# A change to a kernel

A Trainium2 kernel in raw Bass. Each change is traced through the code before it is run; then its result is given, and at the end why.

## The inputs

From the reference program:

~~~python
kernel_name = 'mk_hybrid_d1_jaxref_r8_e1bbb4'
~~~

The reference program's inputs, by name, type and shape:

~~~text
L0_attn_a_x: float32 [4, 512, 128]
L0_attn_a_Wq: float32 [128, 128]
L0_attn_a_bq: float32 [128]
L0_attn_a_Wk: float32 [128, 128]
L0_attn_a_bk: float32 [128]
L0_attn_a_Wv: float32 [128, 128]
L0_attn_a_bv: float32 [128]
L0_attn_a_Wo: float32 [128, 128]
L0_attn_a_bo: float32 [128]
L0_attn_b_Wqkv_w: float32 [3072, 128]
L0_attn_b_Wqkv_b: float32 [3072]
L0_attn_b_Wo_w: float32 [128, 1024]
L0_attn_b_Wo_b: float32 [128]
L0_attn_b_ghost: float32 [16]
L0_ffn_W_r: float32 [128, 128]
L0_ffn_W_k: float32 [128, 128]
L0_ffn_W_v: float32 [128, 128]
L0_ffn_mu_r: float32 [128]
L0_ffn_mu_k: float32 [128]
~~~

## The kernel

This version passes the check below. Parts that the changes do not touch are left out, as marked.

~~~python
from contextlib import ExitStack
import concourse.bass as bass
from concourse import mybir
F32 = mybir.dt.float32
F32R = mybir.dt.float32r
BF16 = mybir.dt.bfloat16
ALU = mybir.AluOpType
ACT = mybir.ActivationFunctionType
AX_X = mybir.AxisListType.X
P = 128
B = 4
S = 512
TILES = S // P
EPS = 1e-5
HEADS = 16
HD_A = P // HEADS
GROUP = 4
GROUPS = HEADS // GROUP
BLK = GROUP * HD_A
SCALE_A = HD_A ** -0.5
M_ROWS = 3 * BLK
HD_B = 64
PAIRS = HEADS // 2
SCALE_B = HD_B ** -0.5
CAUSAL = TILES * (TILES + 1) // 2 * P
ROW_AT = [P * i * (i + 1) // 2 for i in range(TILES + 1)]
COL_AT = [sum((TILES - k) * P for k in range(n)) for n in range(TILES + 1)]
UNITS = [(0,), (1,), (2, 3)]
def nth(b, per, n):
# ... lines 30 to 40 stand in the diff
    batch(B - 1, True, True, False)
    batch(B, True, False, False)
class Chip:
    def __init__(self, nc, ctx):
        self.nc, self.ctx = nc, ctx
    def sb(self, name, shape, dt=F32):
        return self.ctx.enter_context(self.nc.sbuf_tensor(name, shape, dt))
    def sems(self, *names):
        return [self.ctx.enter_context(self.nc.semaphore(n)) for n in names]
def memory(c):
    c.ps = c.ctx.enter_context(c.nc.psum_tensor("ps", [P, 8, 512], F32))
    c.x_res = c.sb("x_res", [P, B * TILES, P])
# ... lines 53 to 78 left out
    c.wr = c.sb("wr", [P, P])
    c.wk = c.sb("wk", [P, P])
    c.wv = c.sb("wv", [P, P])
    c.mu = c.sb("mu", [P, 2])
# ... lines 83 to 87 left out
    c.xn_hi = c.sb("xn_hi", [P, S], F32R)
    c.xn_lo = c.sb("xn_lo", [P, S], F32R)
    c.v_a = c.sb("v_a", [P, TILES, HEADS, BLK])
    c.q_stack = c.sb("q_stack", [P, GROUPS, S], F32R)
    c.k_group = c.sb("k_group", [P, S], F32R)
    c.stack = c.sb("stack", [P, 8, S], F32R)
    c.neg_max = c.sb("neg_max", [P, GROUP, TILES])
    c.max_cols = c.sb("max_cols", [P, TILES, BLK // 2, 2])
    c.probs = c.sb("probs", [P, 8, TILES * S])
    c.o_sb = c.sb("o_sb", [P, S])
# ... lines 98 to 103 stand in the diff
    c.sum_b = c.sb("sum_b", [P, HEADS, TILES])
    c.den_b = c.sb("den_b", [P, 2, TILES])
    c.inv_b = c.sb("inv_b", [P, 2, TILES])
    c.inv_wide = c.sb("inv_wide", [P, TILES, 2, HD_B])
    c.inv_chan = c.sb("inv_chan", [P, S])
def semaphores(c):
    c.first_loaded, c.ka_loaded, c.qa_loaded, c.va_loaded, c.x_loaded, c.boa_loaded, c.woa_loaded = c.sems(
        "first_loaded", "ka_loaded", "qa_loaded", "va_loaded", "x_loaded", "boa_loaded", "woa_loaded")
    c.wb_loaded, c.later_loaded, c.out_stored = c.sems("wb_loaded", "later_loaded", "out_stored")
    c.w_hi, c.w_lo, c.set_const, c.wb_scaled, c.wb_high, c.wb_low = c.sems(
        "w_hi", "w_lo", "set_const", "wb_scaled", "wb_high", "wb_low")
    c.ln_stats, c.ln_mean, c.ln_eps, c.ln_rstd, c.ln_xn, c.ln_turned = c.sems(
        "ln_stats", "ln_mean", "ln_eps", "ln_rstd", "ln_xn", "ln_turned")
    c.xn_hi_ok, c.xn_lo_ok, c.x_bias = c.sems(
        "xn_hi_ok", "xn_lo_ok", "x_bias")
    c.va_ps, c.va_ok, c.ka_ps, c.ka_hi, c.ka_lo, c.km_dve, c.km_act = c.sems(
        "va_ps", "va_ok", "ka_ps", "ka_hi", "ka_lo", "km_dve", "km_act")
    c.qa_ps, c.qa_hi, c.qa_lo, c.n_ps, c.n_max, c.m_hi = c.sems(
        "qa_ps", "qa_hi", "qa_lo", "n_ps", "n_max", "m_hi")
    c.m_lo, c.m_turned, c.m_set, c.t_ps, c.t_exp, c.oa_ps = c.sems(
        "m_lo", "m_turned", "m_set", "t_ps", "t_exp", "oa_ps")
    c.oa_sb, c.oa_turned, c.oa_inv, c.oa_tok, c.at_turned, c.at_sb = c.sems(
        "oa_sb", "oa_turned", "oa_inv", "oa_tok", "at_turned", "at_sb")
    c.woa_ps, c.a_added = c.sems(
        "woa_ps", "a_added")
    c.vb_ps, c.vb_ok, c.qb_ps, c.qb_hi, c.qb_lo, c.kb_ps = c.sems(
        "vb_ps", "vb_ok", "qb_ps", "qb_hi", "qb_lo", "kb_ps")
    c.kb_hi, c.kb_lo, c.s_ps, c.s_max, c.s_exp, c.xp_ps = c.sems(
        "kb_hi", "kb_lo", "s_ps", "s_max", "s_exp", "xp_ps")
    c.xp_act, c.xp_dve, c.den_ok, c.inv_ok, c.wide_ok, c.inv_turned = c.sems(
# ... lines 134 to 140 stand in the diff
        "r_tanh", "k_relu", "kact_ok", "v_ps", "gated_ok", "f_added")
def setup(c, d):
    raw = c.probs[:].rearrange("p s n -> p (s n)")
# ... lines 144 to 147 left out
    with c.nc.Block() as block:
        @block.sync
        def _(sp):
            sp.dma_start(c.x_res[:, 0:TILES, :], d["x"][0].rearrange("(t p) d -> p t d", p=P))\
              .then_inc(c.first_loaded, 16)
            sp.dma_start(raw_ka, d["wka"]).then_inc(c.ka_loaded, 16)
            sp.dma_start(raw_qa, d["wqa"]).then_inc(c.qa_loaded, 16)
            sp.dma_start(raw_va, d["wva"]).then_inc(c.va_loaded, 16)
            for b in range(1, B):
                sp.dma_start(c.x_res[:, b * TILES:(b + 1) * TILES, :],
                             d["x"][b].rearrange("(t p) d -> p t d", p=P)).then_inc(c.x_loaded, 16)
        @block.scalar
        def _(act):
            for dst, src in ((c.ident[:], d["ident"]), (c.bka[:], d["bka"]), (c.head_mask[:], d["head_mask"]),
                             (c.bqa[:], d["bqa"]), (c.bva[:], d["bva"].partition_broadcast(P))):
                act.dma_start(dst, src).then_inc(c.first_loaded, 16)
            act.dma_start(c.boa[:], d["boa"].partition_broadcast(P)).then_inc(c.boa_loaded, 16)
            act.dma_start(c.woa[:], d["woa"]).then_inc(c.woa_loaded, 16)
            act.wait_ge(c.first_loaded, 6 * 16)
        @block.vector
        def _(dve):
            n = 0
            for hi, lo, w, loaded in ((c.wka_hi[:], c.wka_lo[:], raw_ka, c.ka_loaded),
                                      (c.wqa_hi[:], c.wqa_lo[:], raw_qa, c.qa_loaded),
                                      (c.wva_hi[:], c.wva_lo[:], raw_va, c.va_loaded)):
                dve.wait_ge(loaded, 16)
                dve.tensor_copy(hi, w).then_inc(c.w_hi, 1)
                n += 1
                dve.wait_ge(c.w_hi, n)
                dve.tensor_tensor(lo, w, hi.bitcast(F32), ALU.subtract).then_inc(c.w_lo, 1)
        @block.gpsimd
        def _(pool):
# ... lines 180 to 188 stand in the diff
    for dst, src in ((c.v_b[:].rearrange("p t n -> p (t n)")[:, 0:3 * HEADS * HD_B], d["wb"]),
                     (c.causal[:], d["causal"]), (c.bqkb[:], d["bqkb"])):
        sp.dma_start(dst, src).then_inc(c.wb_loaded, 16)
    for dst, src in ((c.wr[:], d["wr"]), (c.wk[:], d["wk"]), (c.wv[:], d["wv"]), (c.mu[:], d["mu"]),
# ... lines 193 to 195 left out
        sp.dma_start(dst, src).then_inc(c.later_loaded, 16)
        n += 16
    sp.wait_ge(c.later_loaded, n)
def split_later_weights(c, pool):
    raw = c.v_b[:].rearrange("p t n -> p (t n)")
    n_q = HEADS * HD_B
    pool.wait_ge(c.wb_loaded, 3 * 16)
    pool.tensor_scalar(raw[:, 0:n_q], raw[:, 0:n_q], SCALE_B, None, ALU.mult).then_inc(c.wb_scaled, 1)
    pool.tensor_scalar(c.bqkb[:, 0, :], c.bqkb[:, 0, :], SCALE_B, None, ALU.mult).then_inc(c.wb_scaled, 1)
# ... lines 205 to 207 left out
    for n in range(3):
# ... lines 209 to 211 left out
        pool.tensor_tensor(c.wb_lo[:, w], raw[:, w], c.wb_hi[:, w].bitcast(F32), ALU.subtract)\
            .then_inc(c.wb_low, 1)
def ln_statistics(c, dve, l, b):
    k = l * B + b
    for t in range(TILES):
        dve.bn_stats(c.stats[:, t, :], c.x_res[:, bass.ds(b * TILES + t, 1), :]
                     .rearrange("p a d -> p (a d)")).then_inc(c.ln_stats, 1)
    dve.wait_ge(c.ln_eps, k)
    dve.wait_ge(c.ln_stats, nth(k, TILES, TILES))
    dve.memset(c.ln_carry[:], 0.0)
    for t in range(TILES):
        dve.bn_aggr(c.mean_var[:, t, :], c.stats[:, t, :]).then_inc(c.ln_mean, 1)
def ln_normalise(c, dve, l, b):
    k = l * B + b
    dve.wait_ge(c.ln_rstd, k + 1)
    dve.wait_ge(c.ln_turned, k)
    for t in range(TILES):
        dve.tensor_scalar(c.xn[:, t, :], c.x_res[:, bass.ds(b * TILES + t, 1), :]
                          .rearrange("p a d -> p (a d)"), c.mean_var[:, t, 0:1], c.rstd[:, t:t + 1],
                          ALU.subtract, ALU.mult).then_inc(c.ln_xn, 1)
def ln_pool(c, pool, l, b):
    k = l * B + b
    pool.wait_ge(c.ln_mean, nth(k, TILES, TILES))
    pool.tensor_tensor(c.var_eps[:], c.mean_var[:, :, 1], c.eps[:], ALU.add).then_inc(c.ln_eps, 1)
    pool.wait_ge(c.ln_eps, k + 1)
    pool.wait_ge(c.ln_xn, nth(k, TILES, 0))
    pool.tensor_tensor(c.rstd[:], c.var_eps[:], c.minus_half[:], ALU.pow).then_inc(c.ln_rstd, 1)
def ln_tensor(c, pe, l, b, bank):
    k = l * B + b
    for t in range(TILES):
        pe.wait_ge(c.ln_xn, nth(k, TILES, t + 1))
        mm = pe.transpose(c.ps[:, bank, t * P:(t + 1) * P], c.xn[:, t, :], c.ident[:])
    mm.then_inc(c.ln_turned, 1)
# ... lines 245 to 249 left out
def add_bias(c, pool, l, b, bias):
    pool.wait_ge(c.ln_xn, nth(l * B + b, TILES, TILES))
# ... lines 252 to 257 stand in the diff
    HALVES = HEADS * 2
    def k_stack(g, j):
        return c.stack[:, GROUP * (g % 2) + j, :]
    def q_stack(g):
# ... lines 262 to 268 stand in the diff
            def project_k(b, g):
                three_passes(pe, ps[:, 7, :], (c.wka_hi[:, g % GROUPS, :], c.wka_lo[:, g % GROUPS, :]), (c.xn_hi[:], c.xn_lo[:]))\
# ... lines 271 to 275 left out
            def project_values(b):
                pe.wait_ge(c.qa_lo, nth(b, GROUPS, 3))
                for t in range(TILES):
                    tok = slice(t * P, (t + 1) * P)
                    mm = three_passes(pe, ps[:, 7, tok], (c.xn_hi[:, tok], c.xn_lo[:, tok]),
                                      (c.wva_hi[:], c.wva_lo[:]))
                mm.then_inc(c.va_ps, 1)
# ... lines 283 to 294 left out
            def turn_maxima(b, g):
                pe.wait_ge(c.m_lo, nth(b, GROUPS, g + 1))
                for qt in range(TILES):
                    mm = pe.transpose(ps[0:BLK, 7, qt * P:(qt + 1) * P],
                                      c.max_cols[:, qt, :, :].rearrange("p a b -> p (a b)"), c.ident[:])
                mm.then_inc(c.m_turned, 1)
            def scores_turned(b, g, i):
# ... lines 302 to 307 left out
                mm = pe.matmul(ps[:, 2 + 2 * (half % 2) + kt % 2, :], k_stack(g, j)[:, kt * P:(kt + 1) * P],
                               q_stack(g), start=True, stop=True)
                if kt % 2 == 1:
                    mm.then_inc(c.t_ps, 1)
            def times_values(b, g, kt):
# ... lines 313 to 316 left out
                for j in range(GROUP):
                    mm = pe.matmul(ps[BLK * j:BLK * (j + 1), 6, :], c.v_a[:, kt, (GROUP * g + j) % HEADS, :],
                                   probs(g, j)[:, kt * S:(kt + 1) * S], start=(kt == 0), stop=(kt == TILES - 1))
                if kt == TILES - 1:
                    mm.then_inc(c.oa_ps, 1)
            def turn_output(b, g):
                pe.wait_ge(c.oa_sb, nth(b, GROUPS, g + 1))
                for qt in range(TILES):
                    mm = pe.transpose(ps[:, 7, qt * P:(qt + 1) * P], c.o_sb[:, qt * P:(qt + 1) * P], c.ident[:])
                mm.then_inc(c.oa_turned, 1)
            def turn_batch(b):
                pe.wait_ge(c.oa_tok, nth(b, GROUPS, 0))
                for t in range(TILES):
                    mm = pe.transpose(ps[:, 7, t * P:(t + 1) * P], c.a_tok[:, t, :], c.ident[:])
                mm.then_inc(c.at_turned, 1)
            def output_product(b):
                pe.wait_ge(c.at_sb, nth(b, 1, 0))
                for t in range(TILES):
                    mm = pe.matmul(ps[:, 7, t * P:(t + 1) * P], c.a_chan[:, t * P:(t + 1) * P], c.woa[:],
                                   start=True, stop=True)
                mm.then_inc(c.woa_ps, 1)
            def step(b, s, prev, own, more):
# ... lines 339 to 345 left out
                for i in range(16):
# ... lines 347 to 350 left out
                    if i == maxima_at:
# ... lines 352 to 355 left out
                        else:
                            pe.wait_ge(c.qa_lo, nth(b, GROUPS, s + 1))
                            if s == 3:
                                pe.wait_ge(c.a_added, nth(b, 1, 0))
# ... lines 360 to 363 left out
                    if own and more and s == 3 and i == 4:
                        pe.wait_ge(c.m_set, nth(b, GROUPS, s))
                        ln_tensor(c, pe, 0, b + 1, 7)
                    if i == output_at:
                        if own and more and s == 3:
# ... lines 369 to 379 left out
                        project_q(b, s + 1)
                    if (own if s >= 2 else prev) and i in VALUES_AT:
# ... lines 382 to 387 stand in the diff
                        turn_batch(b)
                if prev and not own and s == 2:
                    output_product(b)
            ln_tensor(c, pe, 0, 0, 7)
            pe.wait_ge(c.xn_lo_ok, 1)
            project_k(-1, 4)
            project_q(-1, 4)
            pe.wait_ge(c.woa_loaded, 16)
# ... lines 396 to 402 stand in the diff
                rows = slice(BLK, 2 * BLK)
                dve.wait_ge(c.ka_hi, nth(b, GROUPS, g + 1))
                dve.scalar_tensor_tensor(out=c.k_group[rows, :], in0=ps[rows, 7, :], scalar=c.bka[rows, g % GROUPS:g % GROUPS + 1],
                                         in1=c.k_group[rows, :].bitcast(F32), op0=ALU.add, op1=ALU.subtract)\
                   .then_inc(c.ka_lo, 1)
            def q_low(b, g):
                rows = slice(2 * BLK, 3 * BLK)
                dve.wait_ge(c.qa_hi, nth(b, GROUPS, g + 1))
                dve.scalar_tensor_tensor(out=q_stack(g)[rows, :], in0=ps[rows, 7, :],
                                         scalar=c.bqa[rows, g % GROUPS:g % GROUPS + 1], in1=q_stack(g)[rows, :].bitcast(F32),
                                         op0=ALU.add, op1=ALU.subtract).then_inc(c.qa_lo, 1)
            def mask_keys(b, g):
                dve.wait_ge(c.ka_lo, nth(b, GROUPS, g + 1))
                dve.wait_ge(c.t_ps, nth(b, HALVES, 8 * (g - 2) + 2))
                dve.tensor_scalar(k_stack(g, 0), c.k_group[:].bitcast(F32), c.head_mask[:, 0:1], None,
                                  ALU.mult).then_inc(c.km_dve, 1)
# ... lines 419 to 426 left out
            def split_maxima(b, g):
# ... lines 428 to 432 left out
                dve.tensor_tensor(c.max_cols[:, :, 0:GROUP, 1], nm, c.max_cols[:, :, 0:GROUP, 0],
                                  ALU.subtract).then_inc(c.m_lo, 1)
            def divide(b, g):
                at = BLK * (g % GROUPS)
                o = ps[:, 7, :].rearrange("p (t j d) -> p t j d", t=TILES, j=GROUP)
                dve.wait_ge(c.oa_turned, nth(b, GROUPS, g + 1))
                dve.reciprocal(c.inv_a[:], o[:, :, :, HD_A]).then_inc(c.oa_inv, 1)
                dve.wait_ge(c.oa_inv, nth(b, GROUPS, g + 1))
                if g == 0:
                    dve.wait_ge(c.at_turned, nth(b, 1, 0))
                dve.tensor_tensor(c.a_tok[:, :, at:at + BLK].rearrange("p t (j d) -> p t j d", j=GROUP),
                                  o[:, :, :, 0:HD_A],
                                  c.inv_a[:].rearrange("p t (j a) -> p t j a", a=1)
                                  .broadcast_to([P, TILES, GROUP, HD_A]), ALU.mult).then_inc(c.oa_tok, 1)
            def keep_values(b):
                dve.wait_ge(c.va_ps, nth(b, 1, 1))
                dve.wait_ge(c.oa_ps, nth(b, GROUPS, 0))
                dve.tensor_tensor(c.v_a[:, :, :, 0:HD_A],
                                  ps[:, 7, :].rearrange("p (t h d) -> p t h d", t=TILES, h=HEADS),
                                  c.bva[:].rearrange("p (a h d) -> p a h d", a=1, h=HEADS)
                                  .broadcast_to([P, TILES, HEADS, HD_A]), ALU.add).then_inc(c.va_ok, 1)
            def add_output(b):
                dve.wait_ge(c.woa_ps, nth(b, 1, 0))
                dve.wait_ge(c.x_bias, nth(b, 1, 0))
                x_b = c.x_res[:, bass.ds((b - 1) * TILES, TILES), :]
                dve.tensor_tensor(x_b, ps[:, 7, :].rearrange("p (t d) -> p t d", t=TILES), x_b, ALU.add)\
                   .then_inc(c.a_added, 1)
            def input_low(b):
                dve.wait_ge(c.xn_hi_ok, b + 1)
                dve.tensor_tensor(c.xn_lo[:], ps[:, 7, :], c.xn_hi[:].bitcast(F32), ALU.subtract)\
                   .then_inc(c.xn_lo_ok, 1)
            ln_statistics(c, dve, 0, 0)
            ln_normalise(c, dve, 0, 0)
            input_low(0)
            k_low(-1, 4)
            mask_keys(-1, 4)
            q_low(-1, 4)
# ... lines 470 to 477 stand in the diff
                    following = s < 3 or more
                    for i in range(16):
                        maximum(b, s, i)
                        if i == (7 if s == 3 else 5) and (prev or s == 3):
                            divide(b, s - 3)
                        if i == (11 if s == 3 else 8) and following:
                            k_low(b, s + 1)
                        if s < 3 and i == 14:
                            q_low(b, s + 1)
                            mask_keys(b, s + 1)
                        if prev and s == 3 and i == 0:
                            add_output(b)
                        if more and s == 2 and i == 13:
                            ln_statistics(c, dve, 0, b + 1)
                        if more and s == 3 and i == 1:
                            ln_normalise(c, dve, 0, b + 1)
                        if more and s == 3 and i == 5:
                            input_low(b + 1)
                    if more and s == 3:
                        q_low(b, s + 1)
                        mask_keys(b, s + 1)
# ... lines 499 to 505 stand in the diff
                act.wait_ge(c.ka_ps, nth(b, GROUPS, g + 1))
                act.wait_ge(c.km_dve, nth(b, GROUPS, g))
# ... lines 508 to 517 left out
            def mask_keys(b, g, j):
                act.wait_ge(c.ka_lo, nth(b, GROUPS, g + 1))
                act.wait_ge(c.t_ps, nth(b, HALVES, 8 * (g - 2) + 2 * j + 2))
                act.activation(k_stack(g, j), c.k_group[:].bitcast(F32), ACT.Copy, scale=c.head_mask[:, j:j + 1])\
                   .then_inc(c.km_act, 1)
            def set_maxima(b, g):
                act.wait_ge(c.m_turned, nth(b, GROUPS, g + 1))
                act.activation(c.q_stack[M_ROWS:P, g % GROUPS, :], ps[0:BLK, 7, :], ACT.Copy).then_inc(c.m_set, 1)
            def exponentials(b, g, n):
# ... lines 527 to 530 left out
                at = 2 + 2 * (half % 2)
                col = 2 * (n % 2) * S
                act.activation(probs(g, n // 2)[:, col:col + 2 * S].rearrange("p (k n) -> p k n", k=2),
                               ps[:, at:at + 2, :], ACT.Exp, scale=SCALE_A).then_inc(c.t_exp, 1)
            def keep_output(b, g):
                act.wait_ge(c.oa_ps, nth(b, GROUPS, g + 1))
                act.wait_ge(c.oa_turned, nth(b, GROUPS, g))
                act.activation(c.o_sb[:], ps[:, 6, :], ACT.Copy).then_inc(c.oa_sb, 1)
            def keep_turned(b):
                act.wait_ge(c.at_turned, nth(b, 1, 0))
                act.activation(c.a_chan[:], ps[:, 7, :], ACT.Copy).then_inc(c.at_sb, 1)
            def input_high(b):
                act.wait_ge(c.ln_turned, b + 1)
                act.wait_ge(c.qa_ps, nth(b, GROUPS, 0))
                act.wait_ge(c.va_ps, nth(b, 1, 0))
                act.activation(c.xn_hi[:], ps[:, 7, :], ACT.Copy).then_inc(c.xn_hi_ok, 1)
            input_high(0)
            k_high(-1, 4)
            q_high(-1, 4)
            mask_keys(-1, 4, 1)
            def batch(b, prev, own, more):
                for s in range(GROUPS if own else GROUPS - 1):
                    following = own and (s < 3 or more)
                    before = own if s >= 2 else prev
                    last = own if s >= 1 else prev
                    if before:
                        exponentials(b, s - 2, 6)
                    if last:
                        set_maxima(b, s - 1)
                    if before:
                        exponentials(b, s - 2, 7)
                    for n in range(6):
                        if own and n < 2:
# ... lines 564 to 569 stand in the diff
                            k_high(b, s + 1)
                        if following and n == (5 if s == 3 else 3):
                            q_high(b, s + 1)
                    if prev and s == 2:
                        keep_turned(b)
                    if following:
# ... lines 576 to 582 stand in the diff
        @block.gpsimd
        def _(pool):
            ln_pool(c, pool, 0, 0)
            pool.wait_ge(c.boa_loaded, 16)
# ... lines 587 to 599 stand in the diff
    def p_at(p, a):
        at = (2 * (p % 2) + a) * CAUSAL
        return flat[:, at:at + CAUSAL]
    def pt_at(p, a):
        at = (4 + 2 * (p % 2) + a) * CAUSAL
        return flat[:, at:at + CAUSAL]
    def out_at(p):
        at = 8 * CAUSAL + (p % PAIRS) * S
        return flat[:, at:at + S]
# ... lines 609 to 619 left out
    with nc.Block() as block:
        @block.tensor
        def _(pe):
# ... lines 623 to 626 left out
            def scores(b, p, i):
# ... lines 628 to 638 left out
                for a in range(2):
                    mm = pe.matmul(ps[:, 2 * (i % 2) + a, i * P:w], c.ident_bf[:], c.causal_bf[:],
                                   start=False, stop=True)
                mm.then_inc(c.s_ps, 1)
            def turn(b, p, a, u):
                if u == 0:
                    pe.wait_ge(c.s_exp, nth(b, 2 * SCORES, 8 * p + 7 + a))
                if a == 0 and u < 2:
                    if p in VALUE_STEPS:
                        pe.wait_ge(c.vb_ok, nth(b, 2 * TILES, values_before_step(p + 1) - 1 + u))
                    if p == 2:
                        pe.wait_ge(c.b_added, nth(b, TILES, u - 1))
# ... lines 651 to 657 left out
                for kt in UNITS[u]:
                    for qt in range(kt, TILES):
                        at = ROW_AT[qt] + kt * P
                        mm = pe.transpose(ps[:, unit_bank(a, u), col:col + P], p_at(p, a)[:, at:at + P], c.ident[:])
                        col += P
                mm.then_inc(c.xp_ps, 1)
            def turn_reciprocals(b, p):
                pe.wait_ge(c.inv_sb, nth(b, PAIRS, p))
                pe.wait_ge(c.wide_ok, nth(b, PAIRS, p + 1))
                for qt in range(TILES):
                    mm = pe.transpose(ps[:, 7, qt * P:(qt + 1) * P],
                                      c.inv_wide[:, qt, :, :].rearrange("p a d -> p (a d)"), c.ident[:])
                mm.then_inc(c.inv_turned, 1)
            def times_values(b, p, kt):
# ... lines 672 to 677 left out
                for a in range(2):
                    h = (2 * p + a) % HEADS
                    mm = pe.matmul(ps[HD_B * a:HD_B * (a + 1), 6, kt * P:S], c.v_b[:, kt, h * HD_B:(h + 1) * HD_B],
                                   pt_at(p, a)[:, COL_AT[kt]:COL_AT[kt] + w],
                                   start=(kt == 0), stop=(kt == TILES - 1))
                if kt == TILES - 1:
                    mm.then_inc(c.ob_ps, 1)
            def project_values(b, p, n):
# ... lines 686 to 689 left out
                three_passes(pe, ps[:, 4 + n % 2, :], (c.xn_hi[:, tok], c.xn_lo[:, tok]),
                             (c.wb_hi[:, col:col + S], c.wb_lo[:, col:col + S])).then_inc(c.vb_ps, 1)
            def output_product(b, t, own):
# ... lines 693 to 696 left out
                else:
                    pe.wait_ge(c.b_added, nth(b, TILES, t - 5))
                for p in range(PAIRS):
                    mm = pe.matmul(ps[:, 4 + t % 2, 0:P], out_at(p)[:, t * P:(t + 1) * P],
                                   c.wob[:, p, :], start=(p == 0), stop=(p == PAIRS - 1))
                mm.then_inc(c.wob_ps, 1)
            def step(b, p, prev, own, more):
# ... lines 704 to 714 left out
                if ahead:
                    ln_tensor(c, pe, 2, b + 1, 7)
# ... lines 717 to 727 left out
                    project(p + 1, 1, 7, c.kb_ps)
# ... lines 729 to 734 stand in the diff
                    turn(b, p - 1, 1, 0)
# ... lines 736 to 754 left out
                    turn_reciprocals(b, p - 2)
# ... lines 756 to 761 stand in the diff
            ln_tensor(c, pe, 2, 0, 7)
            pe.wait_ge(c.xn_lo_ok, B + 1)
            project(PAIRS, 0, 7, c.qb_ps)
            pe.wait_ge(c.qb_lo, 1)
            project(PAIRS, 1, 7, c.kb_ps)
# ... lines 767 to 773 stand in the diff
                dve.wait_ge(hi_ready, nth(b, PAIRS, p + 1))
                dve.scalar_tensor_tensor(out=part(p, 2 * which + 1), in0=ps[:, 7, :],
                                         scalar=c.bqkb[:, which, p % PAIRS:p % PAIRS + 1], in1=part(p, 2 * which).bitcast(F32),
                                         op0=ALU.add, op1=ALU.subtract).then_inc(done, 1)
            def maxima(b, p, i):
                n = TILES * p + i
                at = 2 * (i % 2)
# ... lines 781 to 783 left out
                dve.tensor_reduce(c.neg_max_b[:, 2 * p:2 * p + 2, i], ps[:, at:at + 2, 0:(i + 1) * P], AX_X,
# ... lines 785 to 790 left out
            def reciprocals(b, p):
# ... lines 792 to 794 left out
                dve.tensor_tensor(c.den_b[:], c.sum_b[:, heads, :],
                                  c.ghost[:, heads].rearrange("p (a b) -> p a b", b=1)
                                  .broadcast_to([P, 2, TILES]), ALU.add).then_inc(c.den_ok, 1)
                dve.wait_ge(c.den_ok, nth(b, PAIRS, p + 1))
                dve.reciprocal(c.inv_b[:], c.den_b[:]).then_inc(c.inv_ok, 1)
            def finish(b, p):
# ... lines 801 to 804 left out
                dve.tensor_tensor(out_at(p), ps[:, 6, :], c.inv_chan[:], ALU.mult).then_inc(c.ob_sb, 1)
            def keep_values(b, n):
# ... lines 807 to 809 left out
                dve.tensor_tensor(c.v_b[:, kt, half * S:(half + 1) * S], ps[:, 4 + n % 2, :],
                                  c.bvb[:, half * S:(half + 1) * S], ALU.add).then_inc(c.vb_ok, 1)
            def add_output(b, t):
                dve.wait_ge(c.wob_ps, nth(b, TILES, t - 3))
                dve.wait_ge(c.x_bias, B + b)
                x_t = c.x_res[:, bass.ds((b - 1) * TILES + t, 1), :].rearrange("p a d -> p (a d)")
                dve.tensor_tensor(x_t, ps[:, 4 + t % 2, 0:P], x_t, ALU.add).then_inc(c.b_added, 1)
            def input_low(b):
                dve.wait_ge(c.xn_hi_ok, B + b + 1)
                dve.tensor_tensor(c.xn_lo[:], ps[:, 7, :], c.xn_hi[:].bitcast(F32), ALU.subtract)\
                   .then_inc(c.xn_lo_ok, 1)
            def step(b, p, prev, own, more):
# ... lines 822 to 855 left out
                if more and p + 2 == PAIRS:
                    ln_normalise(c, dve, 2, b + 1)
# ... lines 858 to 863 stand in the diff
            ln_statistics(c, dve, 2, 0)
            ln_normalise(c, dve, 2, 0)
            input_low(0)
# ... lines 867 to 875 stand in the diff
                act.wait_ge(ps_ready, nth(b, PAIRS, p + 1))
# ... lines 877 to 890 left out
            def copy_turned(b, p, a):
                act.wait_ge(c.xp_ps, nth(b, 3 * HEADS, 6 * p + 3 * a + 1))
                act.wait_ge(c.ob_ps, nth(b, PAIRS, p - 1))
                act.activation(pt_at(p, a)[:, 0:S], ps[:, unit_bank(a, 0), :], ACT.Copy).then_inc(c.xp_act, 1)
            def reciprocal_rows(b, p):
                act.wait_ge(c.inv_turned, nth(b, PAIRS, p + 1))
                act.wait_ge(c.ob_sb, nth(b, PAIRS, p))
                act.activation(c.inv_chan[:], ps[:, 7, :], ACT.Copy).then_inc(c.inv_sb, 1)
            def input_high(b):
                act.wait_ge(c.ln_turned, 2 * B + b + 1)
                act.wait_ge(c.vb_ps, nth(b, 2 * TILES, 0))
                act.wait_ge(c.kb_ps, nth(b, PAIRS, 0))
                act.activation(c.xn_hi[:], ps[:, 7, :], ACT.Copy).then_inc(c.xn_hi_ok, 1)
            def step(b, p, prev, own, more):
# ... lines 905 to 907 left out
                ahead = more and p + 1 == PAIRS
# ... lines 909 to 912 left out
                if ahead:
                    input_high(b + 1)
                if turns:
                    copy_turned(b, p - 1, 0)
                if own:
                    exponentials(b, p, 1)
                if following:
                    high(b, p + 1, 1, c.kb_ps, c.kb_hi)
# ... lines 921 to 930 left out
                if own:
# ... lines 932 to 944 stand in the diff
                pool.wait_ge(c.inv_ok, nth(b, PAIRS, p + 1))
                pool.wait_ge(c.inv_turned, nth(b, PAIRS, p))
                pool.tensor_tensor(c.inv_wide[:], c.inv_b[:].rearrange("p a (t d) -> p t a d", d=1)
                                   .broadcast_to([P, TILES, 2, HD_B]),
                                   c.zero[:].rearrange("p (a b d) -> p a b d", a=1, b=1)
                                   .broadcast_to([P, TILES, 2, HD_B]), ALU.add).then_inc(c.wide_ok, 1)
            ln_pool(c, pool, 2, 0)
            add_bias(c, pool, 2, 0, c.bob)
# ... lines 953 to 958 stand in the diff
                            ln_pool(c, pool, 2, b + 1)
# ... lines 960 to 1069 stand in the diff
        memory(c)
# ... lines 1071 to 1079 stand in the diff
    from concourse.bass_utils import run_bass_kernel_spmd
    a = {k: np.asarray(v) for k, v in inputs.items()}
# ... lines 1082 to 1088 left out
    block, at = rows // BLK, rows % BLK
    head_mask = np.stack([np.where(block < 3, at // HD_A == j, at // 2 == j) for j in range(GROUP)], axis=1)
# ... lines 1091 to 1114 left out
~~~

## The check

Each version is built for the chip and then run in the instruction-level simulator with its race detector on. The run must end, and the outputs must be finite and agree with the reference within bounds. A version can fail by a data race, a semaphore race, a deadlock, NaN or inf, wrong values, a read of memory that it has not written, or a refusal by the build. The simulator fills memory that was never written with NaN and refuses most reads of bytes that still belong to an earlier tile.

## Change 1, to the kernel above

~~~diff
--- before.py
+++ after.py
@@ -30,11 +30,6 @@
     count = b * per + n
     return max(count, 0) if isinstance(b, int) else count
 def each_batch(engine, batch):
-    batch(0, False, True)
-    with engine.Fori(1, B) as b:
-        batch(b, True, True)
-    batch(B, True, False)
-def each_batch_ahead(engine, batch):
     batch(0, False, True, True)
     with engine.Fori(1, B - 1) as b:
         batch(b, True, True, True)
@@ -98,6 +93,7 @@
     c.inv_a = c.sb("inv_a", [P, TILES, GROUP])
     c.a_tok = c.sb("a_tok", [P, TILES, P])
     c.a_chan = c.sb("a_chan", [P, S])
+    c.xt = c.sb("xt", [P, S + 1])
     c.causal = c.sb("causal", [P, P])
     c.v_b = c.sb("v_b", [P, TILES, HEADS * HD_B])
     c.neg_max_b = c.sb("neg_max_b", [P, HEADS, TILES])
@@ -134,7 +130,6 @@
         "xp_act", "xp_dve", "den_ok", "inv_ok", "wide_ok", "inv_turned")
     c.inv_sb, c.ob_ps, c.ob_sb, c.wob_ps, c.b_added = c.sems(
         "inv_sb", "ob_ps", "ob_sb", "wob_ps", "b_added")
-    (c.xt_zero,) = c.sems("xt_zero")
     c.xt_ok, c.dx_ok, c.xr_ok, c.xk_ok, c.r_ps, c.k_ps = c.sems(
         "xt_ok", "dx_ok", "xr_ok", "xk_ok", "r_ps", "k_ps")
     c.r_tanh, c.k_relu, c.kact_ok, c.v_ps, c.gated_ok, c.f_added = c.sems(
@@ -180,9 +175,10 @@
             pool.memset(c.minus_half[:], -0.5).then_inc(c.set_const, 1)
             pool.memset(c.eps[:], EPS).then_inc(c.set_const, 1)
             pool.memset(c.zero[:], 0.0).then_inc(c.set_const, 1)
+            pool.memset(c.xt[:, 0:1], 0.0).then_inc(c.set_const, 1)
             pool.memset(c.max_cols[:], 0.0).then_inc(c.set_const, 1)
             pool.memset(c.v_a[:], 0.0).then_inc(c.set_const, 1)
-            pool.wait_ge(c.set_const, 5)
+            pool.wait_ge(c.set_const, 6)
             pool.memset(c.v_a[:, :, :, HD_A:HD_A + 1], 1.0).then_inc(c.set_const, 1)
 def later_loads(c, sp, d):
     n = 0
@@ -252,6 +248,123 @@
     x_b = c.x_res[:, bass.ds(b * TILES, TILES), :]
     pool.tensor_tensor(x_b, x_b, bias[:].rearrange("p (a d) -> p a d", a=1).broadcast_to([P, TILES, P]),
                        ALU.add).then_inc(c.x_bias, 1)
+class Mixing:
+    def __init__(self, c, f):
+        self.c, self.f, self.l = c, f, 2 * f + 1
+        if f == 0:
+            flat = c.v_b[:].rearrange("p t n -> p (t n)")
+            at = [n * S for n in range(7)]
+        else:
+            flat = c.probs[:].rearrange("p s n -> p (s n)")
+            at = [n * S for n in range(4)] + [8 * CAUSAL + (PAIRS + n) * S for n in range(3)]
+        self.dx, self.xr, self.xk, self.gated, self.relu_k, self.k_act, self.tanh_r = \
+            [flat[:, n:n + S] for n in at]
+    def norm_and_value(self, pe, b, prev=True, own=True):
+        c, ps, k = self.c, self.c.ps, self.f * B + b
+        if own:
+            pe.wait_ge(c.r_tanh, k)
+            ln_tensor(c, pe, self.l, b, 0)
+        if prev:
+            pe.wait_ge(c.kact_ok, k)
+            for t in range(TILES):
+                mm = pe.matmul(ps[:, 1, t * P:(t + 1) * P], self.k_act[:, t * P:(t + 1) * P], c.wv[:],
+                               start=True, stop=True)
+            mm.then_inc(c.v_ps, 1)
+    def key_and_receptance(self, pe, b):
+        c, ps, k = self.c, self.c.ps, self.f * B + b
+        pe.wait_ge(c.gated_ok, k)
+        pe.wait_ge(c.xk_ok, k + 1)
+        pe.matmul(ps[:, 1, :], c.wk[:], self.xk, start=True, stop=True).then_inc(c.k_ps, 1)
+        pe.wait_ge(c.xr_ok, k + 1)
+        pe.wait_ge(c.xt_ok, k + 1)
+        for t in range(TILES):
+            mm = pe.matmul(ps[:, 0, t * P:(t + 1) * P], self.xr[:, t * P:(t + 1) * P], c.wr[:],
+                           start=True, stop=True)
+        mm.then_inc(c.r_ps, 1)
+    def statistics(self, dve, b):
+        if self.f == 0:
+            dve.wait_ge(self.c.a_added, b + 1)
+        else:
+            dve.wait_ge(self.c.b_added, TILES * (b + 1))
+        ln_statistics(self.c, dve, self.l, b)
+    def vector(self, dve, b, prev=True, own=True, more=True):
+        c, ps, k = self.c, self.c.ps, self.f * B + b
+        xt, dx, gated = c.xt, self.dx, self.gated
+        if own:
+            ln_normalise(c, dve, self.l, b)
+        if more:
+            self.statistics(dve, b + 1)
+        if own:
+            dve.wait_ge(c.xt_ok, k + 1)
+            dve.wait_ge(c.xr_ok, k)
+            dve.tensor_tensor(dx, xt[:, 1:S + 1], xt[:, 0:S], ALU.subtract).then_inc(c.dx_ok, 1)
+        if prev:
+            dve.wait_ge(c.r_tanh, k)
+            dve.wait_ge(c.v_ps, k)
+            dve.wait_ge(c.f_added, k - 1)
+            dve.scalar_tensor_tensor(out=gated, in0=self.tanh_r, scalar=1.0, in1=ps[:, 1, :],
+                                     op0=ALU.add, op1=ALU.mult).then_inc(c.gated_ok, 1)
+        if own:
+            dve.wait_ge(c.dx_ok, k + 1)
+            dve.wait_ge(c.k_ps, k)
+            dve.scalar_tensor_tensor(out=self.xk, in0=dx, scalar=c.mu[:, 1:2], in1=xt[:, 0:S],
+                                     op0=ALU.mult, op1=ALU.add).then_inc(c.xk_ok, 1)
+            dve.wait_ge(c.r_ps, k)
+            dve.scalar_tensor_tensor(out=self.xr, in0=dx, scalar=c.mu[:, 0:1], in1=xt[:, 0:S],
+                                     op0=ALU.mult, op1=ALU.add).then_inc(c.xr_ok, 1)
+        if prev:
+            dve.wait_ge(c.gated_ok, k)
+            x_b = c.x_res[:, (b - 1) * TILES:b * TILES, :]
+            dve.scalar_tensor_tensor(out=x_b, in0=gated.rearrange("p (t d) -> p t d", t=TILES),
+                                     scalar=0.5, in1=x_b, op0=ALU.mult, op1=ALU.add).then_inc(c.f_added, 1)
+    def keep_input(self, act, b):
+        c, ps, k = self.c, self.c.ps, self.f * B + b
+        act.wait_ge(c.ln_turned, self.l * B + b + 1)
+        act.wait_ge(c.xr_ok, k)
+        act.activation(c.xt[:, 1:S + 1], ps[:, 0, :], ACT.Copy).then_inc(c.xt_ok, 1)
+    def activations(self, act, b):
+        c, ps, k = self.c, self.c.ps, self.f * B + b
+        act.wait_ge(c.k_ps, k + 1)
+        act.wait_ge(c.kact_ok, k)
+        act.activation(self.relu_k, ps[:, 1, :], ACT.Relu).then_inc(c.k_relu, 1)
+        act.wait_ge(c.k_relu, k + 1)
+        act.wait_ge(c.v_ps, k)
+        act.activation(self.k_act, self.relu_k, ACT.Square).then_inc(c.kact_ok, 1)
+        act.wait_ge(c.r_ps, k + 1)
+        act.wait_ge(c.gated_ok, k)
+        act.activation(self.tanh_r, ps[:, 0, :], ACT.Tanh, scale=0.5).then_inc(c.r_tanh, 1)
+    def pool(self, pool, b):
+        ln_pool(self.c, pool, self.l, b)
+    def store(self, sp, out, batches):
+        for b in batches:
+            sp.wait_ge(self.c.f_added, self.f * B + b + 1)
+            sp.dma_start(out[b].rearrange("(t p) d -> p t d", p=P),
+                         self.c.x_res[:, b * TILES:(b + 1) * TILES, :]).then_inc(self.c.out_stored, 16)
+def last_mixing(c, f, out):
+    mix, last = Mixing(c, f), B - 1
+    with c.nc.Block() as block:
+        @block.tensor
+        def _(pe):
+            mix.norm_and_value(pe, last)
+            mix.key_and_receptance(pe, last)
+            mix.norm_and_value(pe, B, own=False)
+        @block.vector
+        def _(dve):
+            mix.statistics(dve, last)
+            mix.vector(dve, last, more=False)
+            mix.vector(dve, B, own=False, more=False)
+        @block.scalar
+        def _(act):
+            mix.keep_input(act, last)
+            mix.activations(act, last)
+        @block.gpsimd
+        def _(pool):
+            mix.pool(pool, last)
+        if out is not None:
+            @block.sync
+            def _(sp):
+                mix.store(sp, out, (B - 2, B - 1))
+                sp.wait_ge(c.out_stored, B * 16)
 def attention_a(c, d):
     nc, ps = c.nc, c.ps
     MAXIMA = HEADS * TILES
@@ -262,7 +375,9 @@
         return c.q_stack[:, g % GROUPS, :]
     def probs(g, j):
         return c.probs[:, GROUP * (g % 2) + j, :]
+    mix = Mixing(c, 0)
     VALUES_AT = (5, 8, 12, 15)
+    MIX_AT = (6, 11)
     with nc.Block() as block:
         @block.tensor
         def _(pe):
@@ -382,6 +497,10 @@
                         times_values(b, s - 2, VALUES_AT.index(i))
                     if own and s == 1 and i == 15:
                         project_values(b)
+                    if not own and i == MIX_AT[0]:
+                        mix.norm_and_value(pe, s, prev=s > 0)
+                    if not own and i == MIX_AT[1]:
+                        mix.key_and_receptance(pe, s)
                     if prev and s == 2 and i == 15:
                         if own:
                             pe.wait_ge(c.qa_lo, nth(b, GROUPS, 4))
@@ -396,7 +515,7 @@
             def batch(b, prev, own, more):
                 for s in range(GROUPS if own else GROUPS - 1):
                     step(b, s, prev, own, more)
-            each_batch_ahead(pe, batch)
+            each_batch(pe, batch)
         @block.vector
         def _(dve):
             def k_low(b, g):
@@ -470,8 +589,10 @@
             dve.wait_ge(c.x_loaded, (B - 1) * 16)
             def batch(b, prev, own, more):
                 if not own:
-                    for g in (-3, -2, -1):
-                        divide(b, g)
+                    mix.statistics(dve, 0)
+                    for s in range(3):
+                        divide(b, s - 3)
+                        mix.vector(dve, s, prev=s > 0, more=s < 2)
                     add_output(b)
                     return
                 for s in range(GROUPS):
@@ -499,7 +620,7 @@
                     split_maxima(b, s)
                     if s == 1:
                         keep_values(b)
-            each_batch_ahead(dve, batch)
+            each_batch(dve, batch)
         @block.scalar
         def _(act):
             def k_high(b, g):
@@ -564,6 +685,10 @@
                             mask_keys(b, s, n + 2)
                         if last:
                             exponentials(b, s - 1, n)
+                        if not own and n == 1:
+                            mix.keep_input(act, s)
+                        if not own and n == 4:
+                            mix.activations(act, s)
                         if following and s == 3 and n == 0:
                             input_high(b + 1)
                         if following and n == (3 if s == 3 else 1):
@@ -576,7 +701,7 @@
                         mask_keys(b, s + 1, 1)
                     if before:
                         keep_output(b, s - 2)
-            each_batch_ahead(act, batch)
+            each_batch(act, batch)
         @block.sync
         def _(sp):
             later_loads(c, sp, d)
@@ -587,13 +712,17 @@
             add_bias(c, pool, 0, 0, c.boa)
             split_later_weights(c, pool)
             def batch(b, prev, own, more):
+                if not own:
+                    for s in range(3):
+                        mix.pool(pool, s)
                 if more:
                     ln_pool(c, pool, 0, b + 1)
                     add_bias(c, pool, 0, b + 1, c.boa)
-            each_batch_ahead(pool, batch)
-def attention_b(c):
+            each_batch(pool, batch)
+def attention_b(c, out):
     nc, ps = c.nc, c.ps
     SCORES = PAIRS * TILES
+    mix = Mixing(c, 1)
     flat = c.probs[:].rearrange("p s n -> p (s n)")
     def part(p, which):
         return c.stack[:, 4 * (p % 2) + which, :]
@@ -729,6 +858,8 @@
                 if ahead:
                     pe.wait_ge(c.xn_lo_ok, B + b + 2)
                     project(p + 1, 0, 7, c.qb_ps)
+                if not own:
+                    mix.norm_and_value(pe, p, prev=p > 0)
                 if own:
                     scores(b, p, 2)
                 if turns:
@@ -756,6 +887,8 @@
                 if own and p in VALUE_STEPS:
                     for n in (0, 1):
                         project_values(b, p, values_before_step(p) + n)
+                if not own:
+                    mix.key_and_receptance(pe, p)
                 if prev and p == 2:
                     for t in range(TILES):
                         output_product(b, t, own)
@@ -767,7 +900,7 @@
             def batch(b, prev, own, more):
                 for p in range(PAIRS if own else 3):
                     step(b, p, prev, own, more)
-            each_batch_ahead(pe, batch)
+            each_batch(pe, batch)
         @block.vector
         def _(dve):
             def low(b, p, which, hi_ready, done):
@@ -858,6 +991,8 @@
                 if own and p in VALUE_STEPS:
                     for n in (0, 1):
                         keep_values(b, values_before_step(p) + n)
+                if not own:
+                    mix.vector(dve, p, prev=p > 0, more=p < 2)
                 if prev and p == 2:
                     for t in range(TILES):
                         add_output(b, t)
@@ -867,9 +1002,11 @@
             low(-1, PAIRS, 0, c.qb_hi, c.qb_lo)
             low(-1, PAIRS, 1, c.kb_hi, c.kb_lo)
             def batch(b, prev, own, more):
+                if not own:
+                    mix.statistics(dve, 0)
                 for p in range(PAIRS if own else 3):
                     step(b, p, prev, own, more)
-            each_batch_ahead(dve, batch)
+            each_batch(dve, batch)
         @block.scalar
         def _(act):
             def high(b, p, which, ps_ready, done):
@@ -932,13 +1069,19 @@
                     exponentials(b, p, 3)
                 if ahead:
                     reciprocal_rows(b, p - 2)
+                if not own:
+                    mix.keep_input(act, p)
+                    mix.activations(act, p)
             input_high(0)
             high(-1, PAIRS, 0, c.qb_ps, c.qb_hi)
             high(-1, PAIRS, 1, c.kb_ps, c.kb_hi)
             def batch(b, prev, own, more):
-                for p in range(PAIRS if own else 2):
+                for p in range(PAIRS if own else 3):
                     step(b, p, prev, own, more)
-            each_batch_ahead(act, batch)
+            each_batch(act, batch)
+        @block.sync
+        def _(sp):
+            mix.store(sp, out, (0, 1))
         @block.gpsimd
         def _(pool):
             def widen(b, p):
@@ -953,6 +1096,9 @@
             def batch(b, prev, own, more):
                 if prev:
                     widen(b, -1)
+                if not own:
+                    for p in range(3):
+                        mix.pool(pool, p)
                 if own:
                     for p in range(PAIRS - 1):
                         if more and p == PAIRS - 3:
@@ -960,110 +1106,7 @@
                         widen(b, p)
                 if more:
                     add_bias(c, pool, 2, b + 1, c.bob)
-            each_batch_ahead(pool, batch)
-def channel_mixing(c, f, out):
-    nc, ps = c.nc, c.ps
-    l = 2 * f + 1
-    xt, dx, xr, xk, relu_k, k_act, tanh_r, gated = [c.probs[:, n // 2, S * 2 * (n % 2):S * 2 * (n % 2) + S + 1]
-                                                    for n in range(8)]
-    dx, xr, xk, relu_k, k_act, tanh_r, gated = [tile[:, 0:S] for tile in (dx, xr, xk, relu_k, k_act, tanh_r, gated)]
-    with nc.Block() as block:
-        @block.tensor
-        def _(pe):
-            def batch(b, prev, own, more):
-                k = f * B + b
-                if own:
-                    pe.wait_ge(c.xt_ok, k)
-                    ln_tensor(c, pe, l, b, 0)
-                if prev:
-                    pe.wait_ge(c.kact_ok, k)
-                    pe.wait_ge(c.xk_ok, k)
-                    for t in range(TILES):
-                        mm = pe.matmul(ps[:, 3, t * P:(t + 1) * P], k_act[:, t * P:(t + 1) * P], c.wv[:],
-                                       start=True, stop=True)
-                    mm.then_inc(c.v_ps, 1)
-                if own:
-                    pe.wait_ge(c.xk_ok, k + 1)
-                    pe.wait_ge(c.k_relu, k)
-                    pe.matmul(ps[:, 2, :], c.wk[:], xk, start=True, stop=True).then_inc(c.k_ps, 1)
-                    pe.wait_ge(c.xr_ok, k + 1)
-                    pe.wait_ge(c.r_tanh, k)
-                    for t in range(TILES):
-                        mm = pe.matmul(ps[:, 1, t * P:(t + 1) * P], xr[:, t * P:(t + 1) * P], c.wr[:],
-                                       start=True, stop=True)
-                    mm.then_inc(c.r_ps, 1)
-            each_batch_ahead(pe, batch)
-        @block.vector
-        def _(dve):
-            dve.memset(xt[:, 0:1], 0.0).then_inc(c.xt_zero, 1)
-            dve.wait_ge(c.xt_zero, f + 1)
-            ln_statistics(c, dve, l, 0)
-            def batch(b, prev, own, more):
-                k = f * B + b
-                if own:
-                    ln_normalise(c, dve, l, b)
-                if more:
-                    ln_statistics(c, dve, l, b + 1)
-                if own:
-                    dve.wait_ge(c.xt_ok, k + 1)
-                    dve.tensor_tensor(dx, xt[:, 1:S + 1], xt[:, 0:S], ALU.subtract).then_inc(c.dx_ok, 1)
-                if prev:
-                    dve.wait_ge(c.r_tanh, k)
-                    dve.wait_ge(c.v_ps, k)
-                    if own:
-                        dve.wait_ge(c.ln_xn, nth(l * B + b, TILES, TILES))
-                    else:
-                        dve.wait_ge(c.f_added, k - 1)
-                    dve.scalar_tensor_tensor(out=gated, in0=tanh_r, scalar=1.0, in1=ps[:, 3, :],
-                                             op0=ALU.add, op1=ALU.mult).then_inc(c.gated_ok, 1)
-                if own:
-                    dve.wait_ge(c.dx_ok, k + 1)
-                    dve.wait_ge(c.k_ps, k)
-                    dve.scalar_tensor_tensor(out=xk, in0=dx, scalar=c.mu[:, 1:2], in1=xt[:, 0:S],
-                                             op0=ALU.mult, op1=ALU.add).then_inc(c.xk_ok, 1)
-                    dve.wait_ge(c.r_ps, k)
-                    dve.scalar_tensor_tensor(out=xr, in0=dx, scalar=c.mu[:, 0:1], in1=xt[:, 0:S],
-                                             op0=ALU.mult, op1=ALU.add).then_inc(c.xr_ok, 1)
-                if prev:
-                    dve.wait_ge(c.gated_ok, k)
-                    x_b = c.x_res[:, bass.ds((b - 1) * TILES, TILES), :]
-                    dve.scalar_tensor_tensor(out=x_b, in0=gated.rearrange("p (t d) -> p t d", t=TILES),
-                                             scalar=0.5, in1=x_b, op0=ALU.mult, op1=ALU.add).then_inc(c.f_added, 1)
-            each_batch_ahead(dve, batch)
-        @block.scalar
-        def _(act):
-            def batch(b, prev, own, more):
-                k = f * B + b
-                if own:
-                    act.wait_ge(c.ln_turned, l * B + b + 1)
-                    act.wait_ge(c.xr_ok, k)
-                    act.activation(xt[:, 1:S + 1], ps[:, 0, :], ACT.Copy).then_inc(c.xt_ok, 1)
-                    act.wait_ge(c.k_ps, k + 1)
-                    act.activation(relu_k, ps[:, 2, :], ACT.Relu).then_inc(c.k_relu, 1)
-                    act.wait_ge(c.k_relu, k + 1)
-                    act.wait_ge(c.v_ps, k)
-                    act.activation(k_act, relu_k, ACT.Square).then_inc(c.kact_ok, 1)
-                    act.wait_ge(c.r_ps, k + 1)
-                    act.wait_ge(c.gated_ok, k)
-                    act.activation(tanh_r, ps[:, 1, :], ACT.Tanh, scale=0.5).then_inc(c.r_tanh, 1)
-            each_batch_ahead(act, batch)
-        @block.gpsimd
-        def _(pool):
-            ln_pool(c, pool, l, 0)
-            def batch(b, prev, own, more):
-                if more:
-                    ln_pool(c, pool, l, b + 1)
-            each_batch_ahead(pool, batch)
-        if out is not None:
-            @block.sync
-            def _(sp):
-                def batch(b, prev, own, more):
-                    if prev:
-                        sp.wait_ge(c.f_added, f * B + b)
-                        sp.dma_start(out[bass.ds(b - 1, 1), :, :].rearrange("a (t p) d -> p (a t) d", p=P),
-                                     c.x_res[:, bass.ds((b - 1) * TILES, TILES), :]).then_inc(c.out_stored, 16)
-                each_batch_ahead(sp, batch)
-                sp.wait_ge(c.out_stored, B * 16)
+            each_batch(pool, batch)
 def build(nc, d, out):
     with ExitStack() as ctx:
         c = Chip(nc, ctx)
@@ -1071,9 +1114,9 @@
         semaphores(c)
         setup(c, d)
         attention_a(c, d)
-        channel_mixing(c, 0, None)
-        attention_b(c)
-        channel_mixing(c, 1, out)
+        last_mixing(c, 0, None)
+        attention_b(c, out)
+        last_mixing(c, 1, out)
 def kernel(**inputs):
     import numpy as np
     import concourse.bacc as bacc
~~~

### Trace

1. The hunks, in order.
 - `each_batch` now has the four-argument form (0, loop to B-1, then B-1, then B with `own=False`).
 - `xt` is a new tensor [P, 513] fp32. `xt_zero` is removed. Pool zeroes `xt[:, 0:1]`, and the `set_const` wait goes from 5 to 6.
 - `Mixing` is new. It uses PSUM banks 0 and 1, scratch in `v_b` (f=0) or `probs` (f=1), and semaphores `xt_ok`, `dx_ok`, `xr_ok`, `xk_ok`, `r_ps`, `k_ps`, `r_tanh`, `k_relu`, `kact_ok`, `v_ps`, `gated_ok`, `f_added`.
 - `last_mixing` runs batch 3 and finishes batch 2.
 - `attention_a`: PE calls at i=6 and i=11, DVE calls after each `divide`, ACT calls at n=1 and n=4, three Pool calls.
 - `attention_b`: PE `norm_and_value` before `turn(b, p - 1, 1, 0)`, `key_and_receptance` near the step's end, DVE `mix.vector` near the step's end, ACT range 2 to 3, stores of batches 0 and 1, Pool calls.
 - `channel_mixing` is removed.

2. Constants. Are six increments available before the wait? The order is `minus_half`, `eps`, `zero`, `xt`, `max_cols`, `v_a`. Six memsets follow one another in the printed lines, where five stood against the old value 5. The `v_a` ones write therefore still follows the `v_a` zero write. Column 0 of `xt` is written in setup, and `keep_input` writes only 1:513.

3. Scratch extents. f=0 uses 7*512 = 3584 of 4096 floats in `v_b`. f=1 uses 0..2048, and 10240 + 8*512 = 14336 up to 15872, inside 16384. The last pair, index -1, is odd, so its `p_at` starts at 2*1280 = 2560 and its `pt_at` at 6*1280 = 7680. Neither meets 0..2048. `out_at` ends at 14336. For f=0, does Pool still use `v_b` for the raw weights? Pool's `split_later_weights` precedes its tail `ln_pool`, whose `ln_rstd` gates `ln_normalise`; DVE writes `dx` after that.

4. Counts, f=0. `statistics(0)` waits for `a_added >= 1`, and batches 1 to 3 have raised it to 3, which also covers batches 1 and 2. Batch 3 needs 4, given by `add_output(B)`. `ln_statistics` has k=4: `ln_eps >= 4`, reached by the four layer-0 calls. `ln_tensor` waits `ln_xn` 17..20, then `ln_turned` becomes 5, which `keep_input` wants. `last_mixing` has k=3: `f_added >= k-1` is met at k=4 by 3. For f=1, k runs 4..7 and carries on.

5. Bank 0 in the f=0 pipeline. `norm_and_value(1)` overwrites bank 0 after `r_tanh >= 1`, so the tanh read is finished. `key_and_receptance` overwrites it after `xt_ok`, so the copy is finished. Bank 1: K waits `gated_ok >= k`, V waits `kact_ok >= k`, and `kact_ok` follows the Relu through `k_relu`. No two engines use a bank here unordered.

6. The `attention_a` tail, s=0. ACT performs exponentials 0 and 1 before `keep_input` at n=1. PE at i=6 has issued turned-score halves up to 1, and half 3 needs the bank pair released by exponential 1. ACT at n=4 has done exponentials 0..4, enough for halves up to 5 or 6 by i=11. DVE runs `divide(b, -3)`, which waits `oa_turned >= 14`. The turn for it stands at `output_at`, whose value is left out, so whether it is before i=6 is not shown. In own steps other than step 3 DVE divides after maximum 5, and two-bank score buffering suggests an early value. This place stays without a finding.

7. The `attention_b` tail, b=4, p=0. PE reaches
 `mix.norm_and_value(pe, p, prev=p > 0)`
 before
 `turn(b, p - 1, 1, 0)`.
 With own=True inside the method, `ln_tensor(c, pe, 3, 0, 0)` waits `ln_xn >= 12*4 + 1 = 49`. Layer 2 leaves `ln_xn` at 48. The 49th increment comes only from `ln_normalise` inside DVE's `mix.vector(dve, 0)`, printed after `keep_values` and just before `add_output`, at the end of DVE's step. Can DVE get there without anything PE issues later in step 0?

8. DVE's copy work in step p. `copy_turned` on ACT copies only `unit_bank(a, 0)`. Units 1 and 2 need another copier, and `xp_dve` names it. Its lines lie in the omitted 822-855, so the place within the step has to be derived. Score matmuls take banks 0..3, `times_values` bank 6 and the q and k projections bank 7, which leaves 4 and 5 for turned units. That matches `turn` waiting `vb_ok` before reusing them for units 0 and 1. In VALUE_STEPS, PE's `project_values` writes banks 4 and 5 after all the step's turns, and DVE's `keep_values` waits for that product. If DVE copied the a=1 units only after `keep_values`, or in the next step, the passing code would either overwrite unread units or block itself. So the a=1 copies stand before `keep_values`, and therefore before `mix.vector`.

9. Following that in the tail. At p=0 the last pair (-1, real pair 31) must still be turned; `turns` is true there, as the `prev` form of each role and the old tail show. DVE waits for `xp_ps` of pair 31, a=1, unit 1: at least 6*31 + 3 + 2 = 191. PE has issued only the a=0 units when it stops at `norm_and_value`, so `xp_ps` is 189. DVE waits for 191. PE waits for `ln_xn` 49. DVE cannot give 49 until it passes its copies, and PE cannot give 191 until it passes the `ln_xn` wait. That is a cycle.

10. Could Pool or ACT break it? ACT's `copy_turned(b, p - 1, 0)` needs only a=0. Even if Pool's `ln_pool(3, 0)` raised `ln_rstd`, `ln_normalise` would still be behind DVE's in-order queue, as the Trainium skill's PSUM page calls the VectorE queue strict FIFO. No other line increments `ln_xn`. By contrast the old look-ahead put DVE's `ln_normalise` in step PAIRS-2 and PE's `ln_tensor` in step PAIRS-1, a step apart. Here both sit in the same step, with PE early and DVE late.

11. A second link points the same way. `turn_reciprocals(b, p - 2)` also lies after `norm_and_value` in PE's step. DVE's `finish` multiplies by `inv_chan`, which ACT copies from that transpose. The pair index used by `finish` is left out, so this is only a supporting question.

12. Remaining places. The early store of batches 0 and 1 waits `f_added` 5 and 6, with `out_stored` reaching 4*16 by the end. The `mix.vector` slice `(b - 1) * TILES` is an integer in the tail. `xt` adds 2052 bytes per partition; the whole sum cannot be formed from the printed allocations.

13. Weighing. Counts, extents and bank handoffs in the mixing chain close. The cycle between PE's early `ln_xn` wait and DVE's late `ln_normalise` would occur on every schedule, resting on a derived position of DVE's unit copies. The forecast is a deadlock in the tail of `attention_b`.

Verdict before the run: it deadlocks (chance of passing: 21 in 100).

### Result

The version failed with a data race.

~~~text
RaceCondition: Single-core race (core 0)
READ(mu) without proper synchronization with prior op WRITE(mu) that updates later_loaded to 64, but this READ only waited on later_loaded >= 0. The prior op is SDMA packets on HWDGE queue of SP (qSPDynamicHW) engines 0,1,2,3,4,5,6,7,8,9,10,11,12,13,14,15 (#13 on engine 0).
Prior Instruction I-3374 :  SP DMACopy out=[dt.float32@mu_set:[[2, 128], [1, 2]]] in=[dt.float32@in_mu_set:[[2, 128], [1, 2]]] queue=qSPDynamicHW mode=Copy oob_is_err=True cce_op=AluOpType.bypass single_packet=False ant_dge_precooked=True  update:S[later_loaded]+=16
Current Instruction I-2681 : DVE TensorScalarPtr wait:S[k_ps]>=0 out=[dt.float32@v_b_set+1024:[[4096, 128], [1, 512]]] in=[dt.float32@v_b_set:[[4096, 128], [1, 512]], dt.float32@mu_set+1:[[2, 128], [1, 1]], dt.float32@xt_set:[[513, 128], [1, 512]]] op0=AluOpType.mult reverse0=False op1=AluOpType.add reverse1=False apply_transpose=False is_tensor_scalar_addr=False is_scalar_tensor_tensor=True is_tensor_tensor_scan=False negate_second_output=False  update:S[xk_ok]++1
~~~

## Trying a fix

The message names DVE's `TensorScalarPtr` that updates `xk_ok`: `mu_set+1` is `c.mu[:, 1:2]`, read in `mix.vector`. SP's DMA fills `c.mu` as the fourth load on `later_loaded`, 4 * 16 = 64. DVE waited for none of it (`>= 0`); `k_ps>=0` is its own k=0 wait. Formerly a block's end stood between. The calls of `mix` put into `attention_a` share the block with `later_loads`, so PE's reads of `wk`, `wr` and `wv` have the same slip. A wait for 64 on `later_loaded` may count later DMAs' increments, and its total is not printed. A separate semaphore for these four loads, awaited for 64 by both engines, is needed. Steps 7 to 9 also give a likely cycle in `attention_b`; `norm_and_value` moves behind the turns there.

~~~diff
--- before.py
+++ after.py
@@ -107,4 +107,5 @@
         "first_loaded", "ka_loaded", "qa_loaded", "va_loaded", "x_loaded", "boa_loaded", "woa_loaded")
     c.wb_loaded, c.later_loaded, c.out_stored = c.sems("wb_loaded", "later_loaded", "out_stored")
+    (c.mix_loaded,) = c.sems("mix_loaded")
     c.w_hi, c.w_lo, c.set_const, c.wb_scaled, c.wb_high, c.wb_low = c.sems(
         "w_hi", "w_lo", "set_const", "wb_scaled", "wb_high", "wb_low")
@@ -186,5 +187,7 @@
                      (c.causal[:], d["causal"]), (c.bqkb[:], d["bqkb"])):
         sp.dma_start(dst, src).then_inc(c.wb_loaded, 16)
-    for dst, src in ((c.wr[:], d["wr"]), (c.wk[:], d["wk"]), (c.wv[:], d["wv"]), (c.mu[:], d["mu"]),
+    for dst, src in ((c.wr[:], d["wr"]), (c.wk[:], d["wk"]), (c.wv[:], d["wv"]), (c.mu[:], d["mu"])):
+        sp.dma_start(dst, src).then_inc(c.mix_loaded, 16)
+    for dst, src in (
                      (c.ghost[:], d["ghost"].partition_broadcast(P)), (c.bob[:], d["bob"].partition_broadcast(P)),
                      (c.bvb[:], d["bvb"].partition_broadcast(P)),
@@ -192,4 +195,5 @@
         sp.dma_start(dst, src).then_inc(c.later_loaded, 16)
         n += 16
+    sp.wait_ge(c.mix_loaded, 4 * 16)
     sp.wait_ge(c.later_loaded, n)
 def split_later_weights(c, pool):
@@ -274,4 +278,5 @@
         c, ps, k = self.c, self.c.ps, self.f * B + b
         pe.wait_ge(c.gated_ok, k)
+        pe.wait_ge(c.mix_loaded, 4 * 16)
         pe.wait_ge(c.xk_ok, k + 1)
         pe.matmul(ps[:, 1, :], c.wk[:], self.xk, start=True, stop=True).then_inc(c.k_ps, 1)
@@ -306,4 +311,5 @@
                                      op0=ALU.add, op1=ALU.mult).then_inc(c.gated_ok, 1)
         if own:
+            dve.wait_ge(c.mix_loaded, 4 * 16)
             dve.wait_ge(c.dx_ok, k + 1)
             dve.wait_ge(c.k_ps, k)
@@ -859,6 +865,4 @@
                     pe.wait_ge(c.xn_lo_ok, B + b + 2)
                     project(p + 1, 0, 7, c.qb_ps)
-                if not own:
-                    mix.norm_and_value(pe, p, prev=p > 0)
                 if own:
                     scores(b, p, 2)
@@ -889,4 +893,5 @@
                         project_values(b, p, values_before_step(p) + n)
                 if not own:
+                    mix.norm_and_value(pe, p, prev=p > 0)
                     mix.key_and_receptance(pe, p)
                 if prev and p == 2:
~~~

All four increments of 16 must arrive for 64, and no other DMA raises `mix_loaded`, so both engines read landed data. PE's first `wv` product follows its waiting `key_and_receptance`. The new semaphore takes the place of `xt_zero` in the total. The moved call lets the turns run before PE waits for `ln_xn`. Risks are the omitted rest of the load tuple, the omitted tail of ACT's third step, and space for `xt`. Chance of passing: 77 in 100.

The patched version passed the check.

The pass confirms that the separate count for the four loads supplies the missing order in the simulator; the patched version was not run on a chip. The fault is cured. The text before the patch says that a separate semaphore awaited by both engines is needed, and that is too strict. A wait for the full total on `later_loaded` would also order the reads, and PE's own wait adds no order, because its wait for `xk_ok >= k + 1` already follows DVE's wait for `mix_loaded`. The second `for` line was cut on a guess that the left-out lines continue the tuple, and the build bears this out. Moving `norm_and_value` gives up its place ahead of the turns; no run tested that move alone, so the cycle that it answers stays likely, not proven.

## Why change 1 failed

The deciding rule, from the Trainium skill's DMA page, is that data from a DMA is ordered before a reader by a wait for the full count of its completion semaphore. In the passing kernel the end of the `attention_a` block, with SP's `sp.wait_ge(c.later_loaded, n)` in it, protected the reads in `channel_mixing`.

On a chip. The missing order is real there too, since nothing makes DVE wait for the landing. The loads are issued long before the tail, so stale data may be rare; not run.

The trace in hindsight. No step visited the wait at the end of the `attention_a` Block, ahead of which the mixing of batches 0 to 2 now runs. Step 13 weighed the mixing chain as closed on its counts, extents and bank handoffs, without the order of its loaded constants, and so forecast a deadlock where the run stopped at a data race. Step 3 asked about Pool's `split_later_weights` and the scratch in `v_b` and `probs`, and step 4 counted semaphores. Neither asked who loads the constants that the mixing reads. The printed `sp.dma_start(dst, src).then_inc(c.later_loaded, 16)`, the lone SP wait and the new calls inside `attention_a` would have shown it.

Steps 7 to 9 name a second fault, a cycle in the tail of `attention_b`. The count 49 holds, but the place of DVE's copies and its wait for 191 rest on lines left out, so it stays likely and was not shown by a run. Even if true it ranks later, because the `mu` read in `attention_a` comes first on every schedule. The patched version does not have that cycle, since it moves `norm_and_value` behind the turns.

To carry over. When code moves from a later Block into the Block that loads its constants, list every DMA-loaded tensor it reads and check that each reading engine, or a chain leading to it, waits for that load's full count.
